# A change to a kernel

A Trainium2 kernel in raw Bass. Each change is traced through the code before it is run; then its result is given, and at the end why.

## The inputs

From the reference program:

~~~python
kernel_name = 'mk_hybrid_d1_jaxref_r8_9f1d19'
~~~

The reference program's inputs, by name, type and shape:

~~~text
L0_attn_a_x: float32 [4, 512, 256]
L0_attn_a_Wq: float32 [256, 256]
L0_attn_a_bq: float32 [256]
L0_attn_a_Wk: float32 [256, 256]
L0_attn_a_bk: float32 [256]
L0_attn_a_Wv: float32 [256, 256]
L0_attn_a_bv: float32 [256]
L0_attn_a_Wo: float32 [256, 256]
L0_attn_a_bo: float32 [256]
L0_attn_b_Wv: float32 [256, 256]
L0_attn_b_Wg: float32 [256, 256]
L0_attn_b_bg: float32 [256]
L0_attn_b_Wq: float32 [256, 256]
L0_attn_b_bq: float32 [256]
L0_attn_b_Wo: float32 [256, 256]
L0_ffn_W1: float32 [1024, 256]
L0_ffn_W2: float32 [256, 1024]
L0_ffn_W3: float32 [1024, 256]
~~~

## The kernel

This version passes the check below. Parts that the changes do not touch are left out, as marked.

~~~python
from contextlib import ExitStack
import concourse.bass as bass
from concourse import mybir
F32 = mybir.dt.float32
F32R = mybir.dt.float32r
ALU = mybir.AluOpType
ACT = mybir.ActivationFunctionType
AX = mybir.AxisListType
P = 128
BATCH, SEQ, D = 4, 512, 256
HEADS, HD = 16, 16
HID = 1024
TT = SEQ // P
KD = D // P
GROUPS = 4
GH = HEADS // GROUPS
FT = HID // P
SLOTS = GROUPS * TT * GH
AHEAD = 25
TURN = 15
OUT_PE, OUT_ADD = (5, 10), (9, 14)
LN_PE = (18, 20)
STAT_AT, NORM_AT = (40, 41, 42, 43), (53, 54, 55, 56)
LN_LATER = 42
QK_PE, QK_OUT, RING_IN = (21, 25, 29, 33), (25, 29, 33, 37), (26, 30, 34, 49)
V_PE, V_PLACE = (38, 42), (48, 49, 57)
QUIET = (SLOTS - AHEAD + 3) // 4 * 4
SPLIT_AT = (41, 42, 43, 44, 45, 46, 47, 54, 57, 59, 61, 63)
OUT_SLOT = 2
LAG = 2
QROWS = 4 * HD
MROW = 96
DMA = 16
EPS = 1e-5
DECAY = 0.95
MSCALE = float((1.0 - DECAY) ** 0.5)
QI, KI = 0, 1
def build(nc, x, wq, wk, wv, wo, bqk_d, bv, bo, mv_, mg, mq, bgq_d, mo, w1, w2, w3, ident_d, had_d, out):
    ctx = ExitStack()
    with ctx:
        def sb(name, shape, dt=F32):
            return ctx.enter_context(nc.sbuf_tensor(name, shape, dt))
        def sem(name):
            return ctx.enter_context(nc.semaphore(name))
        X = sb("X", [P, BATCH * TT, D])
        XNs = sb("XNs", [P, TT, D])
        xf = sb("xf", [P, KD, SEQ])
        xTh = sb("xTh", [P, 2, KD, SEQ], F32R)
        xTl = sb("xTl", [P, 2, KD, SEQ], F32R)
        ring = sb("ring", [P, GROUPS, 2, GH, SEQ], F32R)
        PR = sb("PR", [P, 8, SEQ])
        Vp = sb("Vp", [P, TT, HEADS, 2 * HD])
        vst = sb("vst", [P, TT, D])
        qf = sb("qf", [P, 2, SEQ])
        qh = sb("qh", [P, 2, SEQ], F32R)
        ql = sb("ql", [P, 2, SEQ], F32R)
        OT = sb("OT", [P, SEQ // 32, 32])
# ... lines 58 to 63 left out
        WOh = sb("WOh", [P, GROUPS, D], F32R)
        WOl = sb("WOl", [P, GROUPS, D], F32R)
        bqk = sb("bqk", [P, 4])
# ... lines 67 to 79 left out
        eps = sb("eps", [P, BATCH * TT])
        mhalf = sb("mhalf", [P, BATCH * TT])
        decay = sb("decay", [P, 1])
        spare = sb("spare", [P, 1])
        credit = sb("credit", [P, 1])
        PS = ctx.enter_context(nc.psum_tensor("PS", [P, 8, SEQ], F32))
        OB, MB = PS[:, 6, :], PS[:, 7, :]
        qscr = nc.dram_tensor("qk_scratch", [BATCH, 2, 2, 2, HD, HEADS // 2, SEQ], F32, kind="Internal").ap()
        mscr = nc.dram_tensor("max_scratch", [GROUPS, 2 * GH * TT, P // 32, 32], F32, kind="Internal").ap()
        wscr = nc.dram_tensor("weight_scratch", [4, P, KD * HID], F32, kind="Internal").ap()
        W_UP, W_LIN, W_DOWN, W_MEM = range(4)
        def parts(slot):
            v = ring[:, slot, :, :, :].rearrange("p a h n -> p a (h n)")
            return v[:, 0, :], v[:, 1, :]
        def quarter(slot, i):
            return tuple(v[:, i * SEQ:(i + 1) * SEQ] for v in parts(slot))
        x_in = [sem(f"x_in{b}") for b in range(BATCH)]
        wqk_in, wv_in, wo_in, bias_in, ident_in, const_in = (sem(n) for n in ("wqk_in", "wv_in", "wo_in", "bias_in",
                                                                          "ident_in", "const_in"))
        w2_in = sem("w2_in")
        fill_in = [sem(f"fill_in{g}") for g in range(GROUPS)]
        zero_done, one_done, pool_init, whi_done, wlo_done, had_ready, had_copied, fly_done = (
            sem(n) for n in ("zero_done", "one_done", "pool_init", "whi_done", "wlo_done", "had_ready",
                             "had_copied", "fly_done"))
        bst_done, mom_done, veps_done, rstd_done, xns_ready, lnT_ready, x_f, x_hi, x_lo = (
            sem(n) for n in ("bst_done", "mom_done", "veps_done", "rstd_done", "xns_ready", "lnT_ready", "x_f", "x_hi",
                             "x_lo"))
        qk_ready, qk_f, qk_hi, qk_lo, v_ready, v_copied, vp_ready, bo_added = (
            sem(n) for n in ("qk_ready", "qk_f", "qk_hi", "qk_lo", "v_ready", "v_copied", "vp_ready", "bo_added"))
        scr_out = [sem("scr_out0"), sem("scr_out1")]
        ring_in = [sem(f"ring_in{g}") for g in range(GROUPS)]
        s1_ready, max_done, mh_done, ml_done, mt_ready, mscr_out = (
            sem(n) for n in ("s1_ready", "max_done", "mh_done", "ml_done", "mt_ready", "mscr_out"))
        mrow_in = [sem(f"mrow_in{g}") for g in range(GROUPS)]
        st_ready, exp_done, av_done, ot_done, rec_done, otn_done, aof_ready, aoh_done, aol_done, wo_ready, x_done = (
            sem(n) for n in ("st_ready", "exp_done", "av_done", "ot_done", "rec_done", "otn_done", "aof_ready",
                             "aoh_done", "aol_done", "wo_ready", "x_done"))
        scr_w = [sem(f"scr_w{g}") for g in range(4)]
        w_in = [sem(f"w_in{g}") for g in range(4)]
        lhi_done, llo_done, mem_hi, mem_lo = (sem(n) for n in ("lhi_done", "llo_done", "mem_hi", "mem_lo"))
        g_ready, u_ready, sg_done, hf_done, hh_done, hl_done, y_ready = (
            sem(n) for n in ("g_ready", "u_ready", "sg_done", "hf_done", "hh_done", "hl_done", "y_ready"))
        bg_ready, bq_ready, bv_ready, bsg_done, bsq_done, bst2_done, scan_done, load_done, lh_done, ll_done = (
            sem(n) for n in ("bg_ready", "bq_ready", "bv_ready", "bsg_done", "bsq_done", "bst2_done", "scan_done",
                             "load_done", "lh_done", "ll_done"))
        out_done = sem("out_done")
        def windows(eng, slot, tail):
            for k in range(TURN):
                slot(0, k, True, False)
            with eng.Fori(0, BATCH - 1) as b:
                for k in range(TURN, SLOTS):
                    slot(b, k, False, False)
                for k in range(TURN):
                    slot(b + 1, k, False, False)
            for k in range(TURN, SLOTS):
                slot(BATCH - 1, k, False, True)
            tail(BATCH)
        block = ctx.enter_context(nc.Block())
        @block.sync
        def _(sp):
# ... lines 140 to 146 left out
            sp.dma_start(ident[:, :], ident_d).then_inc(ident_in, DMA)
            sp.dma_start(bqk[:, :], bqk_d).then_inc(bias_in, DMA)
            sp.dma_start(PR[:, 0:4, :].rearrange("p a (u n) -> p (a u) n", n=D),
                         w2.rearrange("(f p) n -> p f n", p=P)).then_inc(w2_in, DMA)
            sp.dma_start(had[:, :], had_d).then_inc(w2_in, DMA)
            sp.dma_start(vst[:, :, :], wo.rearrange("g p n -> p g n")).then_inc(wo_in, DMA)
            def constant_rows(g):
                sp.dma_start(ring[QROWS:MROW, g, :, :, :].rearrange("p a h n -> p (a h) n").bitcast(F32),
                             OTn[0:MROW - QROWS, :, :].rearrange("p a c -> p (a c)").unsqueeze(1)
                             .broadcast_to([MROW - QROWS, 2 * GH, SEQ])).then_inc(fill_in[g], DMA)
                sp.dma_start(ring[MROW:MROW + 2, g, KI, :, :].bitcast(F32),
                             AOf[0:2, :].unsqueeze(1).broadcast_to([2, GH, SEQ])).then_inc(fill_in[g], DMA)
# ... lines 159 to 166 left out
            def scratch_out(b, n):
                sp.wait_ge(qk_lo, 4 * b + n + 1)
                mt, qk = n // 2, n % 2
                for part, t in ((0, qh), (1, ql)):
                    sp.dma_start(qscr[b, qk, part, mt, :, :, :].rearrange("r h n -> (r h) n"),
                                 t[:, n % 2, :].bitcast(F32)).then_inc(scr_out[n % 2], DMA)
            def ring_load(b, g, only=None):
                mt, h0 = g // 2, GH * (g % 2)
                for qk in (QI, KI) if only is None else (only,):
                    sp.wait_ge(scr_out[qk], 2 * DMA * (2 * b + mt + 1))
                    for a in range(2):
                        dst = ring[32 * a:32 * a + 32, g, qk, :, :].rearrange("p h n -> p (h n)").bitcast(F32)
                        if qk == QI:
                            src = qscr[b, qk, a, mt, :, h0:h0 + GH, :].rearrange("r h n -> r (h n)")
                            src = src.unsqueeze(0).broadcast_to([2, HD, GH * SEQ])
                        else:
                            src = qscr[b, qk, :, mt, :, h0:h0 + GH, :].rearrange("a r h n -> a r (h n)")
                        sp.dma_start(dst, src).then_inc(ring_in[g], DMA)
            def max_rows(b, g):
                sp.wait_ge(mt_ready, 4 * b + g + 1)
                sp.dma_start(mscr[g, :, :, :].rearrange("k c n -> c k n"), mT[:, :]).then_inc(mscr_out, DMA)
                sp.wait_ge(mscr_out, DMA * (4 * b + g + 1))
                sp.dma_start(ring[MROW:MROW + 2, g, QI, :, :].rearrange("p h n -> p (h n)").bitcast(F32),
                             mscr[g, :, :, :].rearrange("(a k) c n -> a (k c n)", a=2)).then_inc(mrow_in[g], DMA)
            def weights_in(w):
                sp.wait_ge(st_ready, SLOTS * (BATCH - 1) + 16 * (w + 1))
                sp.wait_ge(scr_w[w], (4 if w == W_MEM else 1) * DMA)
                sp.dma_start(parts(w)[1].bitcast(F32), wscr[w, :, :]).then_inc(w_in[w], DMA)
            def layout(w, j, k, src):
                sp.dma_start(wscr[w, :, j * SEQ:(j + k) * SEQ].rearrange("p (k n) -> p k n", k=KD),
                             src.rearrange("(k p) n -> p k n", p=P)).then_inc(scr_w[w], DMA)
# ... lines 198 to 211 left out
            def slot(b, k, first, last):
                g, i = k // 16, k % 16
                if k == 1 and not first:
                    sp.wait_ge(st_ready, SLOTS * b)
                    ring_load(b, 3)
                if i == 9 and not (last and g == 3):
                    max_rows(b + (g + 1) // GROUPS, (g + 1) % GROUPS)
                if first and k == 10:
                    layout(W_UP, 0, 4, w1)
                    layout(W_LIN, 0, 4, w3)
                if first and k == TURN - 1:
                    for j, src in enumerate((mv_, mg, mq, mo)):
                        layout(W_MEM, j, 1, src)
                if not last:
                    if k in QK_OUT:
                        scratch_out(b + 1, QK_OUT.index(k))
                    if k in RING_IN:
                        g1, qk = ((0, QI), (0, KI), (1, None), (2, None))[RING_IN.index(k)]
                        sp.wait_ge(st_ready, SLOTS * b + 16 * (g1 + 1))
                        ring_load(b + 1, g1, qk)
                elif k in (19, 33, 49):
                    weights_in(g - 1)
# ... lines 234 to 240 left out
        def _(pe):
            def mm(dst, lhsT, rhs, start, stop):
                return nc.tensor.matmul(dst, lhsT, rhs, start=start, stop=stop, skip_group_check=True)
            def split_mm(dst, pairs, start=True, stop=True):
                n = 3 * len(pairs)
                ops = [(l, r) for ll, lh, rl, rh in pairs for l, r in ((ll, rh), (lh, rl), (lh, rh))]
                for i, (l, r) in enumerate(ops):
                    last = mm(dst, l, r, start and i == 0, stop and i == n - 1)
                return last
            def ln_transpose(L, dt, bank):
                for t in range(TT):
                    last = nc.tensor.transpose(bank[:, t * P:(t + 1) * P], XNs[:, t, dt * P:(dt + 1) * P], ident[:, :])
                last.then_inc(lnT_ready, 1)
            def xt(par, kt):
                return xTl[:, par, kt, :], xTh[:, par, kt, :]
            def project_qk(b, n, part, bank=MB):
                w, m = n % 2, n // 2 * P
                ops = [(1, 1, 0), (1, 1, 1), (0, 1, 0), (0, 1, 1), (0, 0, 0), (0, 0, 1)]
                if n == 0 and part == 2:
                    pe.wait_ge(x_lo, 2 * (b + 1))
                for i in (2 * part, 2 * part + 1):
                    lo, r, kt = ops[i]
                    lhsT = (WAl if lo else WAh)[:, w, kt, m:m + P]
                    last = mm(bank, lhsT, xt(0, kt)[r], i == 0, i == 5)
                if part == 2:
                    last.then_inc(qk_ready, 1)
            def project_v(b, half, part, bank=MB):
                ops = [(t, kt, l, w) for t in range(2) for kt in range(KD) for l, w in ((0, WAh), (1, WAl), (1, WAh))]
                for i in range(4 * part, 4 * part + 4):
                    t, kt, l, w = ops[i]
                    tok = (2 * half + t) * P
                    last = mm(bank[:, t * D:(t + 1) * D], xt(0, kt)[l][:, tok:tok + P], w[:, 2, kt, :],
                              i % 6 == 0, i % 6 == 5)
                if part == 2:
                    last.then_inc(v_ready, 1)
            def out_projection(b, half, part):
                for t in range(2):
                    ts = slice((2 * half + t) * P, (2 * half + t + 1) * P)
                    last = split_mm(MB[:, t * D:(t + 1) * D],
                                    [(AOl[:, part, ts], AOh[:, part, ts], WOl[:, part, :], WOh[:, part, :])],
                                    part == 0 and t == 0, part == GROUPS - 1)
                if part == 3:
                    last.then_inc(wo_ready, 1)
            def score_qk(b, kk, fresh=False, first=False):
                g, i = kk // 16, kk % 16
                j, t = i // TT, i % TT
                if i == 0:
                    pe.wait_ge(ring_in[g], 4 * DMA * (b + 1))
                    if fresh or first:
                        pe.wait_ge(fill_in[g], 2 * DMA)
                if not (fresh and kk < 3):
                    pe.wait_ge(max_done, SLOTS * b + (kk and kk - 2))
                mm(PS[:, 3 + kk % 3, :], ring[0:MROW, g, QI, j, t * P:(t + 1) * P], ring[0:MROW, g, KI, j, :],
                   True, True).then_inc(s1_ready, 1)
            def score_kq(b, k, first):
                g, i = k // 16, k % 16
                if first and k == 0:
                    pe.wait_ge(v_copied, 2)
                kt, j = i // GH, i % GH
                if i == 0:
                    pe.wait_ge(mrow_in[g], DMA * (b + 1))
                if not (first and k < 3):
                    pe.wait_ge(exp_done, SLOTS * b + (k and k - 2))
                mm(PS[:, k % 3, :], ring[0:MROW + 2, g, KI, j, kt * P:(kt + 1) * P], ring[0:MROW + 2, g, QI, j, :],
                   True, True).then_inc(st_ready, 1)
            def weigh_values(b, g, kt, first=False):
                s = 4 * b + g
                pe.wait_ge(exp_done, 16 * s + 4 * kt + 4)
                if kt == 0:
                    pe.wait_ge(vp_ready, s + 1)
                    if not first:
                        pe.wait_ge(ot_done, s)
                for j in range(GH):
                    last = mm(OB[32 * j:32 * j + 32, :], Vp[:, kt, GH * g + j, :], PR[:, (4 * kt + j) % 8, :],
                              kt == 0, kt == TT - 1)
                last.then_inc(av_done, 1)
            pe.wait_ge(ident_in, DMA)
            pe.wait_ge(xns_ready, 1)
            for dt in range(KD):
                ln_transpose(0, dt, PS[:, dt, :])
            pe.wait_ge(wlo_done, 3)
            pe.wait_ge(x_hi, 2)
            for n in range(4):
                if n == 2:
                    pe.wait_ge(w2_in, 2 * DMA)
                    for j in range(FT // 2):
                        last = mm(PS[:, (0, 1, 6, 7)[j], :], had[:, :], PR[:, j, :], True, True)
                    last.then_inc(had_ready, 1)
                for part in range(3):
                    project_qk(0, n, part, PS[:, 2 + n, :])
            pe.wait_ge(had_copied, 1)
            for half in range(2):
                for part in range(3):
                    project_v(0, half, part, PS[:, half, :])
            pe.wait_ge(qk_f, 4)
            for kk in range(AHEAD):
                score_qk(0, kk, True)
            def slot(b, k, first, last):
                g, i = k // 16, k % 16
                score_kq(b, k, first)
                if first and k == TURN - 1:
                    pe.wait_ge(fill_in[GROUPS - 1], 2 * DMA)
                if i % 4 == (2 if last and k >= QUIET else 1):
                    if i > 3:
                        weigh_values(b, g, i // 4 - 1, first and g == 0)
                    elif g:
                        weigh_values(b, g - 1, TT - 1, first and g == 1)
                    elif not first:
                        weigh_values(b - 1, GROUPS - 1, TT - 1)
                kk = k + AHEAD
                if kk < SLOTS:
                    score_qk(b, kk, False, first)
                elif not last:
                    score_qk(b + 1, kk - SLOTS)
                if not first and (OUT_PE[0] <= k < OUT_PE[0] + 4 or OUT_PE[1] <= k < OUT_PE[1] + 4):
                    if k == OUT_PE[0]:
                        pe.wait_ge(aol_done, 4 * b)
                        pe.wait_ge(v_copied, 2 * b + 2)
                    if k == OUT_PE[0] + 3:
                        pe.wait_ge(aol_done, 4 * b + 1)
                    half = int(k >= OUT_PE[1])
                    if k == OUT_PE[1]:
                        pe.wait_ge(x_done, 2 * b - 1)
                    out_projection(b - 1, half, k - OUT_PE[half])
                if k == LN_PE[0] + LN_LATER * last:
                    pe.wait_ge(xns_ready, b + 2)
                    ln_transpose(b + 1, 0, MB)
                if k == LN_PE[1] + LN_LATER * last:
                    pe.wait_ge(x_f, 2 * b + 3)
                    ln_transpose(b + 1, 1, MB)
                if not last:
                    for n, k0 in enumerate(QK_PE):
                        if k == k0 and n == 0:
                            pe.wait_ge(x_hi, 2 * b + 4)
                        elif k == k0:
                            pe.wait_ge(qk_f, 4 * b + 4 + n)
                        if k0 <= k < k0 + 3:
                            project_qk(b + 1, n, k - k0)
                    for half, k0 in enumerate(V_PE):
                        if k == k0 and half == 0:
                            pe.wait_ge(qk_f, 4 * b + 8)
                        elif k == k0:
                            pe.wait_ge(v_copied, 2 * b + 3)
                        if k0 <= k < k0 + 3:
                            project_v(b + 1, half, k - k0)
            def tail(b):
                weigh_values(b - 1, GROUPS - 1, TT - 1)
                pe.wait_ge(x_f, 2 * b + 2)
                pe.wait_ge(max_done, SLOTS * b)
                for g in range(GROUPS):
# ... lines 391 to 399 left out
            windows(pe, slot, tail)
            def ffn_chunk(p, n, f0, par, last, left=None):
                w1h, w1l = (v.rearrange("p (k n) -> p k n", k=KD) for v in parts(W_UP))
                w3h, w3l = (v.rearrange("p (k n) -> p k n", k=KD) for v in parts(W_LIN))
                w2h, w2l = (v.rearrange("p (f n) -> p f n", f=FT) for v in parts(W_DOWN))
                def down(f):
                    if f == 0:
                        pe.wait_ge(x_done, 2 * (n + BATCH))
                    pe.wait_ge(hl_done, FT * f0 + f + 1)
                    for t in range(TT):
                        ts = slice(t * P, (t + 1) * P)
                        last_ = split_mm(PS[:, 4 + t // 2, t % 2 * D:(t % 2 + 1) * D],
                                         [(AOl[:, f % 4, ts], AOh[:, f % 4, ts], w2l[:, f, :], w2h[:, f, :])],
                                         f == 0 and t % 2 == 0, f == FT - 1)
                        if f == FT - 1 and t % 2:
                            last_.then_inc(y_ready, 1)
                pe.wait_ge(x_lo, 2 * (n + BATCH + 1))
                for f in range(FT):
                    fs = slice(f * P, (f + 1) * P)
# ... lines 419 to 432 left out
            def memory_phase():
                wh, wl = (v.rearrange("p (w k n) -> p w k n", w=4, k=KD) for v in parts(W_MEM))
                tiles = ((1, bg_ready), (0, bv_ready), (2, bq_ready))
                def products(par, m, w, x_lo_part, x_hi_part, ready=None):
                    ms_ = slice(m * P, (m + 1) * P)
                    ops = [(wt[:, w, k, ms_], xTh[:, par, k, :]) for k in range(KD) for wt in (wl, wh)] * x_hi_part
                    ops += [(wh[:, w, k, ms_], xTl[:, par, k, :]) for k in range(KD)] * x_lo_part
                    for i, (l, r) in enumerate(ops):
                        last = mm(PS[:, 3 * m + w, :], l, r, i == 0 and x_hi_part, i == len(ops) - 1 and x_lo_part)
                    if ready:
                        last.then_inc(ready, 1)
                def load_out(c, m):
                    pe.wait_ge(ll_done, KD * c + m + 1)
                    for t in range(TT):
                        ts = slice(t * P, (t + 1) * P)
                        last = split_mm(PS[:, 6 + t // 2, t % 2 * D:(t % 2 + 1) * D],
                                        [(AOl[:, m, ts], AOh[:, m, ts], wl[:, 3, m, :], wh[:, 3, m, :])],
                                        m == 0 and t % 2 == 0, m == KD - 1)
                        if m == KD - 1 and t % 2:
                            last.then_inc(y_ready, 1)
                pe.wait_ge(x_lo, 2 * (2 * BATCH + 1))
                for w, ready in tiles:
                    products(0, 0, w, True, True, ready)
                pe.wait_ge(x_done, 4 * BATCH)
                for c in range(BATCH):
                    n = BATCH + c
                    for w, ready in tiles:
                        if w == 2:
                            pe.wait_ge(xns_ready, n + BATCH + 2)
                            for dt in range(KD):
                                ln_transpose(n + 1, dt, PS[:, 6 + dt, :])
                        products(c % 2, 1, w, True, True, ready)
                    pe.wait_ge(x_f, 2 * (n + BATCH + 2))
                    load_out(c, 0)
                    if c < BATCH - 1:
                        pe.wait_ge(x_hi, 2 * (n + BATCH + 2))
                        for w, _ in tiles:
                            products(1 - c % 2, 0, w, False, True)
                    if c < BATCH - 1:
                        load_out(c, 1)
                        pe.wait_ge(x_lo, 2 * (n + BATCH + 2))
                        for w, ready in tiles:
                            products(1 - c % 2, 0, w, True, False, ready)
                return lambda: load_out(BATCH - 1, 1)
            pe.wait_ge(llo_done, 3 * 4)
            with pe.Fori(0, 2) as i:
                for cc in range(2):
                    ffn_chunk(0, 2 * i + cc, 2 * i + cc, cc, False)
            pe.wait_ge(mem_lo, 4)
            last_load_out = memory_phase()
            for c in range(BATCH):
                ffn_chunk(2, 2 * BATCH + c, BATCH + c, c % 2, c == BATCH - 1, last_load_out if c == 0 else None)
        @block.scalar
        def _(act):
            def hi(dst, src, scale=1.0):
                return nc.scalar.activation(dst, src, ACT.Copy, scale=scale)
            def ln_evacuate(L, dt, bank, fresh=False):
                act.wait_ge(lnT_ready, 2 * L + dt + 1)
                if not fresh:
                    act.wait_ge(x_lo, 2 * L - 1 + dt)
                hi(xf[:, dt, :], bank).then_inc(x_f, 1)
            def ln_hi(L, dt, par):
                act.wait_ge(x_f, 2 * L + dt + 1)
                hi(xTh[:, par, dt, :], xf[:, dt, :]).then_inc(x_hi, 1)
            def qk_evacuate(b, n, bank=MB, fresh=False):
                act.wait_ge(qk_ready, 4 * b + n + 1)
                if not fresh:
                    act.wait_ge(qk_lo, 4 * b + n - 1)
                nc.scalar.activation(qf[:, n % 2, :], bank, ACT.Identity, bias=bqk[:, n:n + 1]).then_inc(qk_f, 1)
            def qk_split(b, n, fresh=False):
                act.wait_ge(qk_f, 4 * b + n + 1)
                if not fresh:
                    act.wait_ge(scr_out[n % 2], 2 * DMA * (2 * b + n // 2))
                hi(qh[:, n % 2, :], qf[:, n % 2, :]).then_inc(qk_hi, 1)
            def v_evacuate(b, half, bank=MB, fresh=False):
                act.wait_ge(v_ready, 2 * b + half + 1)
                if not fresh:
                    act.wait_ge(vp_ready, 4 * b)
                hi(vst[:, 2 * half:2 * half + 2, :].rearrange("p t n -> p (t n)"), bank).then_inc(v_copied, 1)
            act.wait_ge(wqk_in, 2 * DMA)
            for i in range(2):
                hi(WAh[:, i, :, :].rearrange("p k n -> p (k n)"), qf[:, i, :]).then_inc(whi_done, 1)
            act.wait_ge(wv_in, DMA)
            hi(WAh[:, 2, :, :].rearrange("p k n -> p (k n)"), xf[:, 0, :]).then_inc(whi_done, 1)
            act.wait_ge(wlo_done, 3)
            for dt in range(KD):
                ln_evacuate(0, dt, PS[:, dt, :], True)
                ln_hi(0, dt, 0)
            act.wait_ge(bias_in, DMA)
            for n in range(4):
                if n == 2:
                    act.wait_ge(had_ready, 1)
                    for j in range(FT // 2):
                        last = hi(PR[:, j, :], PS[:, (0, 1, 6, 7)[j], :], 1.0 / HID ** 0.5)
                    last.then_inc(had_copied, 1)
                qk_evacuate(0, n, PS[:, 2 + n, :], n < 2)
                qk_split(0, n, n < 2)
            act.wait_ge(wo_in, DMA)
            hi(WOh[:, :, :].rearrange("p g n -> p (g n)"), vst[:, :, :].rearrange("p t n -> p (t n)")).then_inc(whi_done, 1)
            act.wait_ge(wlo_done, 4)
            for half in range(2):
                v_evacuate(0, half, PS[:, half, :], True)
            act.wait_ge(fly_done, 3)
            def slot(b, k, first, last):
                g, i = k // 16, k % 16
                act.wait_ge(st_ready, SLOTS * b + k + 1)
                if k % 4 == 0 and not (first and k < 8):
                    act.wait_ge(av_done, 16 * b + k // 4 - 1)
                if k == 4 and first:
                    act.wait_ge(scr_w[W_DOWN], DMA)
                nc.scalar.activation(PR[:, k % 8, :], PS[:, k % 3, :], ACT.Exp, scale=HD ** -0.5).then_inc(exp_done, 1)
                if i == OUT_SLOT + 4 and not (first and g == 0):
                    act.wait_ge(aof_ready, 4 * b + g)
                    hi(AOh[:, (g - 1) % GROUPS, :], AOf[:, :]).then_inc(aoh_done, 1)
                for dt in range(KD):
                    if k == LN_PE[dt] + LN_LATER * last:
                        ln_evacuate(b + 1, dt, MB)
                    if k == LN_PE[dt] + LN_LATER * last + 1:
                        ln_hi(b + 1, dt, 0)
                if not last:
                    for n, k0 in enumerate(QK_PE):
                        if k == k0 + 2:
                            qk_evacuate(b + 1, n)
                        if k == k0 + 3:
                            qk_split(b + 1, n)
                    if k - 2 in V_PE:
                        v_evacuate(b + 1, V_PE.index(k - 2))
            def tail(b):
                act.wait_ge(aof_ready, 4 * b)
                hi(AOh[:, GROUPS - 1, :], AOf[:, :]).then_inc(aoh_done, 1)
            windows(act, slot, tail)
            def ffn_chunk(n, f0, par, last):
                for f in range(FT):
                    act.wait_ge(g_ready, FT * f0 + f + 1)
                    nc.scalar.activation(PR[:, f % 2, :], PS[:, f % 2, :], ACT.Silu).then_inc(sg_done, 1)
                    act.wait_ge(hf_done, FT * f0 + f + 3)
                    hi(AOh[:, f % 4, :], PR[:, 2 + f % 2, :]).then_inc(hh_done, 1)
                    if f == 5 and not last:
                        for dt in range(KD):
                            ln_evacuate(n + BATCH + 1, dt, PS[:, 6 + dt, :])
                            ln_hi(n + BATCH + 1, dt, 1 - par)
            def mem_chunk(n, par):
                c0 = n - BATCH
                def sigmoid(dst, bank, bias, ready, m, done):
                    act.wait_ge(ready, KD * c0 + m + 1)
                    nc.scalar.activation(dst, bank, ACT.Sigmoid, bias=bias).then_inc(done, 1)
                def gate(m):
                    sigmoid(PR[:, m, :], PS[:, 3 * m + 1, :], bgq[:, m:m + 1], bg_ready, m, bsg_done)
                def query(m):
                    sigmoid(PR[:, 2 + m, :], PS[:, 3 * m + 2, :], bgq[:, 2 + m:3 + m], bq_ready, m, bsq_done)
                def load_hi(m):
                    act.wait_ge(load_done, KD * c0 + m + 1)
                    hi(AOh[:, m, :], PR[:, 4 + m, :]).then_inc(lh_done, 1)
                gate(0)
                query(0)
# ... lines 588 to 604 left out
        def _(dve):
            def pause():
                nc.vector.memset(spare[:, :], 0.0)
            def tile_statistics(x_tile, column):
                return nc.vector.bn_stats(bst[:, column, :], X[:, x_tile, :])
            def moments(n0, count, n):
                dve.wait_ge(bst_done, n)
                pause()
                for t in range(count):
                    last = nc.vector.bn_aggr(mom[:, n0 + t, :], bst[:, n0 + t, :])
                last.then_inc(mom_done, 1)
            def statistics(X0, n0, count, n):
                for t in range(count):
                    last = tile_statistics(X0 + t, n0 + t)
                last.then_inc(bst_done, 1)
                moments(n0, count, n)
            def normalise_tile(x_tile, column, t):
                return nc.vector.tensor_scalar(XNs[:, t, :], X[:, x_tile, :], mom[:, bass.ds(column, 1), 0],
                                               rstd[:, bass.ds(column, 1)], ALU.subtract, ALU.mult)
            def normalise(X0, n0, L, fresh=False):
                if not fresh:
                    dve.wait_ge(lnT_ready, 2 * L)
                for t in range(TT):
                    last = normalise_tile(X0 + t, n0 + t, t)
                last.then_inc(xns_ready, 1)
            def lo(dst, src, h):
                return nc.vector.tensor_tensor(dst, src, h.bitcast(F32), ALU.subtract)
            nc.vector.memset(AOf[:, :], 1.0).then_inc(one_done, 1)
            nc.vector.memset(OTn[:, :, :], 0.0).then_inc(zero_done, 1)
            nc.vector.memset(decay[:, :], DECAY)
            dve.wait_ge(x_in[0], DMA)
            statistics(0, 0, TT, 1)
            for i in range(3):
                if i == 2:
                    dve.wait_ge(rstd_done, 1)
                    normalise(0, 0, 0, True)
                dve.wait_ge(whi_done, i + 1)
                raw = xf[:, 0, :] if i == 2 else qf[:, i, :]
                lo(WAl[:, i, :, :].rearrange("p k n -> p (k n)"), raw, WAh[:, i, :, :].rearrange("p k n -> p (k n)"))\
                    .then_inc(wlo_done, 1)
            for dt in range(KD):
                dve.wait_ge(x_hi, dt + 1)
                lo(xTl[:, 0, dt, :], xf[:, dt, :], xTh[:, 0, dt, :]).then_inc(x_lo, 1)
            for n in range(4):
                if n == 2:
                    for b in range(1, BATCH):
                        dve.wait_ge(x_in[b], DMA)
                    statistics(TT, TT, (BATCH - 1) * TT, 2)
                dve.wait_ge(qk_hi, n + 1)
                lo(ql[:, n % 2, :], qf[:, n % 2, :], qh[:, n % 2, :]).then_inc(qk_lo, 1)
            def row_max(b, kk):
                dve.wait_ge(s1_ready, SLOTS * b + kk + 1)
                nc.vector.tensor_reduce(mxr[:, kk // 16 % 2, kk % 16:kk % 16 + 1], PS[:, 3 + kk % 3, :], AX.X, ALU.max)\
                    .then_inc(max_done, 1)
            def split_max(b, g, fresh=False):
                s, m = 4 * b + g, mxr[:, g % 2, :]
                dve.wait_ge(max_done, 16 * s + 16)
                nc.vector.tensor_scalar(ms[:, 0, :].bitcast(F32R), m, -1.0, None, ALU.mult).then_inc(mh_done, 1)
                dve.wait_ge(mh_done, s + 1)
                nc.vector.scalar_tensor_tensor(ms[:, 1, :], m, -1.0, ms[:, 0, :], ALU.mult, ALU.subtract)\
                    .then_inc(ml_done, 1)
            def transpose_max(s, first=False):
                dve.wait_ge(ml_done, s + 1)
                if not first:
                    dve.wait_ge(mscr_out, DMA * s)
                nc.vector.transpose(mT[:, :], ms[:, :, :].rearrange("p a k -> p (a k)")).then_inc(mt_ready, 1)
            def maxima(b, kk, fresh=False):
                row_max(b, kk)
                if kk % 16 == 15:
                    split_max(b, kk // 16)
                    transpose_max(4 * b + kk // 16, fresh)
            for kk in range(AHEAD):
                maxima(0, kk, True)
                if kk == 15:
                    dve.wait_ge(whi_done, 4)
                    lo(WOl[:, :, :].rearrange("p g n -> p (g n)"), vst[:, :, :].rearrange("p t n -> p (t n)"),
                       WOh[:, :, :].rearrange("p g n -> p (g n)")).then_inc(wlo_done, 1)
            def outputs(s, step):
                if step == 0:
                    dve.wait_ge(av_done, 4 * s)
                    nc.vector.transpose(OT[:, :, :].rearrange("p a c -> p (a c)"), OB).then_inc(ot_done, 1)
                elif step == 1:
                    dve.wait_ge(ot_done, s)
                    nc.vector.reciprocal(rec[:, :], OT[:, :, HD]).then_inc(rec_done, 1)
                elif step == 2:
                    dve.wait_ge(otn_done, s)
                    dve.wait_ge(aol_done, s)
                    nc.vector.transpose(AOf[:, :], OTn[:, :, :].rearrange("p a c -> p (a c)")).then_inc(aof_ready, 1)
            def w_split(w, i):
                if i == 0:
                    dve.wait_ge(w_in[w], DMA)
                h, raw = quarter(w, i)
                nc.vector.tensor_copy(h, raw.bitcast(F32)).then_inc(lhi_done, 1)
                if w != W_UP:
                    dve.wait_ge(lhi_done, 4 * w + i + 1)
                    lo(raw, raw.bitcast(F32), h).then_inc(llo_done, 1)
            def add_attention(b, half, bank=MB):
                dve.wait_ge(wo_ready, 2 * b + half + 1)
                dve.wait_ge(bo_added, b + 1)
                v = X[:, bass.ds(TT * b + 2 * half, 2), :].rearrange("p t n -> p (t n)")
                nc.vector.tensor_tensor(v, v, bank, ALU.add).then_inc(x_done, 1)
            def slot(b, k, first, last):
                g, i = k // 16, k % 16
                kk = k + AHEAD
                if k in OUT_ADD and not first:
                    add_attention(b - 1, OUT_ADD.index(k))
                if first and k == TURN - 1:
                    dve.wait_ge(fill_in[GROUPS - 1], 2 * DMA)
                if OUT_SLOT <= i < OUT_SLOT + 3 and not (first and g == 0):
                    outputs(4 * b + g, i - OUT_SLOT)
                if kk < SLOTS:
                    maxima(b, kk)
                elif not last:
                    maxima(b + 1, kk - SLOTS)
                if k == TURN and not last:
                    normalise(TT * (b + 1), TT * (b + 1), b + 1)
                if last:
                    if k in STAT_AT:
                        t = STAT_AT.index(k)
                        if t == 0:
                            dve.wait_ge(x_done, 2 * b)
                        done = tile_statistics(t, t)
                        if t == TT - 1:
                            done.then_inc(bst_done, 1)
                    if k == STAT_AT[-1] + 1:
                        moments(0, TT, 3)
                    if k in NORM_AT:
                        t = NORM_AT.index(k)
                        if t == 0:
                            dve.wait_ge(rstd_done, 3)
                            dve.wait_ge(lnT_ready, 2 * BATCH)
                        done = normalise_tile(t, t, t)
                        if t == TT - 1:
                            done.then_inc(xns_ready, 1)
                if last and k in SPLIT_AT:
                    w_split(*divmod(SPLIT_AT.index(k), 4))
            def tail(b):
                for step in range(3):
                    outputs(4 * b, step)
                for half in range(2):
                    add_attention(b - 1, half, PS[:, (7, 5)[half], :])
            dve.wait_ge(rstd_done, 2)
            windows(dve, slot, tail)
            def prepare(n, X0):
                statistics(X0, 0, TT, n + 4)
            def ffn_chunk(n, f0, c4, X0, last, split_mem=False, prepared=False):
                for f in range(FT):
                    dve.wait_ge(u_ready, FT * f0 + f + 1)
# ... lines 753 to 755 left out
                    dve.wait_ge(hh_done, FT * f0 + f + 1)
                    lo(AOl[:, f % 4, :], PR[:, 2 + f % 2, :], AOh[:, f % 4, :]).then_inc(hl_done, 1)
                    if f == 1 and not last and not prepared:
                        dve.wait_ge(x_done, 2 * (n + BATCH))
# ... lines 760 to 764 left out
                    if split_mem and f == 5:
                        dve.wait_ge(w_in[W_MEM], DMA)
                        h, raw = (v[:, bass.ds(n * SEQ, SEQ)] for v in parts(W_MEM))
                        nc.vector.tensor_copy(h, raw.bitcast(F32)).then_inc(mem_hi, 1)
                    if split_mem and f == 6:
                        dve.wait_ge(mem_hi, n + 1)
                        lo(raw, raw.bitcast(F32), h).then_inc(mem_lo, 1)
                add_output(n, c4, 4)
            def add_output(n, c4, bank):
                for half in range(2):
                    dve.wait_ge(y_ready, 2 * n + half + 1)
                    v = X[:, bass.ds(c4 + 2 * half, 2), :].rearrange("p t n -> p (t n)")
                    nc.vector.tensor_tensor(v, v, PS[:, bank + half, :], ALU.add).then_inc(x_done, 1)
            def mem_chunk(n, c4, X0, X1):
                c0 = n - BATCH
                for m in range(KD):
# ... lines 781 to 795 left out
                    dve.wait_ge(lh_done, KD * c0 + m + 1)
                    lo(AOl[:, m, :], store, AOh[:, m, :]).then_inc(ll_done, 1)
                    if m:
                        dve.wait_ge(x_done, 2 * (n + BATCH))
# ... lines 800 to 802 left out
            def following(i, cc):
                return TT * (2 * i + 1) if cc == 0 else 2 * TT * (1 - i)
# ... lines 805 to 816 left out
        def _(pool):
            def reciprocal_deviation(n0, count, n):
                pool.wait_ge(mom_done, n)
                nc.gpsimd.tensor_tensor(veps[:, n0:n0 + count], mom[:, n0:n0 + count, 1], eps[:, n0:n0 + count], ALU.add)\
                    .then_inc(veps_done, 1)
                pool.wait_ge(veps_done, n)
                nc.gpsimd.tensor_tensor(rstd[:, n0:n0 + count], veps[:, n0:n0 + count], mhalf[:, n0:n0 + count], ALU.pow)\
                    .then_inc(rstd_done, 1)
            def lo(dst, src, h):
                return nc.gpsimd.tensor_tensor(dst, src, h.bitcast(F32), ALU.subtract)
            def x_lo_part(L, dt, par):
                pool.wait_ge(x_hi, 2 * L + dt + 1)
                lo(xTl[:, par, dt, :], xf[:, dt, :], xTh[:, par, dt, :]).then_inc(x_lo, 1)
            def qk_lo_part(b, n):
                pool.wait_ge(qk_hi, 4 * b + n + 1)
                lo(ql[:, n % 2, :], qf[:, n % 2, :], qh[:, n % 2, :]).then_inc(qk_lo, 1)
            def place_values(b, g, fresh=False):
                pool.wait_ge(v_copied, 2 * b + 2)
                if not fresh:
                    pool.wait_ge(av_done, 16 * b + 4 * g - 12)
                cs = slice(g * GH * HD, (g + 1) * GH * HD)
                nc.gpsimd.tensor_tensor(Vp[:, :, GH * g:GH * (g + 1), 0:HD],
                                        vst[:, :, cs].rearrange("p t (h c) -> p t h c", c=HD),
                                        bvt[:, cs].rearrange("p (h c) -> p h c", c=HD).unsqueeze(1)
                                        .broadcast_to([P, TT, GH, HD]), ALU.add).then_inc(vp_ready, 1)
            def divide(s):
                pool.wait_ge(rec_done, s)
                nc.gpsimd.tensor_tensor(OTn[:, :, 0:HD], OT[:, :, 0:HD],
                                        rec[:, :].unsqueeze(2).broadcast_to([P, SEQ // 32, HD]), ALU.mult)\
                    .then_inc(otn_done, 1)
            def output_lo(s, g):
                pool.wait_ge(aoh_done, s)
                lo(AOl[:, g, :], AOf[:, :], AOh[:, g, :]).then_inc(aol_done, 1)
            def add_bo(b):
                v = X[:, bass.ds(TT * b, TT), :]
                nc.gpsimd.tensor_tensor(v, v, bot[:, :].unsqueeze(1).broadcast_to([P, TT, D]), ALU.add).then_inc(bo_added, 1)
            nc.gpsimd.memset(mhalf[:, :], -0.5)
            nc.gpsimd.memset(eps[:, :], EPS).then_inc(pool_init, 1)
            nc.gpsimd.memset(Vp[:, :, :, HD:HD + 1], 1.0).then_inc(pool_init, 1)
            nc.gpsimd.memset(Vp[:, :, :, HD + 1:], 0.0).then_inc(hf_done, 2)
            pool.wait_ge(pool_init, 2)
            reciprocal_deviation(0, TT, 1)
            pool.wait_ge(had_copied, 1)
            for st in range(3):
                r = 1 << st
                src, dst = (PR[:, 4 * h:4 * h + 4, :].rearrange("p a n -> p (a n)")
                            .rearrange("p (m u r) -> p m u r", u=2, r=r * D) for h in (st % 2, 1 - st % 2))
                if st:
                    pool.wait_ge(fly_done, st)
                nc.gpsimd.tensor_tensor(dst[:, :, 0, :], src[:, :, 0, :], src[:, :, 1, :], ALU.add)
                nc.gpsimd.tensor_tensor(dst[:, :, 1, :], src[:, :, 0, :], src[:, :, 1, :], ALU.subtract).then_inc(fly_done, 1)
            pool.wait_ge(const_in, 3 * DMA)
            for g in range(GROUPS):
                place_values(0, g, True)
            reciprocal_deviation(TT, (BATCH - 1) * TT, 2)
            pool.wait_ge(xns_ready, 1)
            add_bo(0)
            def slot(b, k, first, last):
                g, i = k // 16, k % 16
                if first and k == TURN - 1:
                    pool.wait_ge(fill_in[GROUPS - 1], 2 * DMA)
                if i == OUT_SLOT + 1 and not (first and g == 0):
                    divide(4 * b + g)
                if k == OUT_SLOT + 4 and not first:
                    output_lo(4 * b, GROUPS - 1)
                if k == 9 and not first:
                    place_values(b, GROUPS - 1)
                if k == 50 and not last:
                    pool.wait_ge(xns_ready, b + 2)
                    add_bo(b + 1)
                if k == STAT_AT[-1] + 2 and last:
                    reciprocal_deviation(0, TT, 3)
                for dt in range(KD):
                    if k == LN_PE[dt] + LN_LATER * last + 1:
                        x_lo_part(b + 1, dt, 0)
                if k > 16 and i == OUT_SLOT + 4:
                    output_lo(4 * b + k // 16, k // 16 - 1)
                if not last:
                    if k - 3 in QK_PE:
                        qk_lo_part(b + 1, QK_PE.index(k - 3))
                    if k in V_PLACE:
                        place_values(b + 1, V_PLACE.index(k))
                if last and k in SPLIT_AT[:4]:
                    n = SPLIT_AT.index(k)
                    pool.wait_ge(lhi_done, n + 1)
                    h, raw = quarter(W_UP, n)
                    lo(raw, raw.bitcast(F32), h).then_inc(llo_done, 1)
            nc.gpsimd.memset(credit[:, :], 0.0).then_inc(aol_done, 1)
            def tail(b):
                divide(4 * b)
                output_lo(4 * b, GROUPS - 1)
            windows(pool, slot, tail)
            def prepare(n, par):
                reciprocal_deviation(0, TT, n + 4)
                for dt in range(KD):
                    x_lo_part(n + BATCH + 1, dt, 1 - par)
# ... lines 913 to 918 left out
def kernel(**inputs):
# ... lines 920 to 927 left out
    bqk = np.stack([a["attn_a_bq"][order].reshape(KD, P), a["attn_a_bk"][order].reshape(KD, P)], 1).reshape(2 * KD, P).T
# ... lines 929 to 940 left out
    args = {k: nc.dram_tensor(f"in_{k}", v.shape, mb.dt.from_np(v.dtype), kind="ExternalInput").ap()
            for k, v in arrays.items()}
    args["out"] = nc.dram_tensor("out_0", [BATCH, SEQ, D], F32, kind="ExternalOutput").ap()
# ... lines 944 to 947 left out
~~~

## The check

Each version is built for the chip and then run in the instruction-level simulator with its race detector on. The run must end, and the outputs must be finite and agree with the reference within bounds. A version can fail by a data race, a semaphore race, a deadlock, NaN or inf, wrong values, a read of memory that it has not written, or a refusal by the build. The simulator fills memory that was never written with NaN and refuses most reads of bytes that still belong to an earlier tile.

## Change 1, to the kernel above

~~~diff
--- before.py
+++ after.py
@@ -98,6 +98,7 @@
                                                                           "ident_in", "const_in"))
         w2_in = sem("w2_in")
         fill_in = [sem(f"fill_in{g}") for g in range(GROUPS)]
+        wol_done = sem("wol_done")
         zero_done, one_done, pool_init, whi_done, wlo_done, had_ready, had_copied, fly_done = (
             sem(n) for n in ("zero_done", "one_done", "pool_init", "whi_done", "wlo_done", "had_ready",
                              "had_copied", "fly_done"))
@@ -323,6 +324,7 @@
             for n in range(4):
                 if n == 2:
                     pe.wait_ge(w2_in, 2 * DMA)
+                    pe.wait_ge(x_f, 2)
                     for j in range(FT // 2):
                         last = mm(PS[:, (0, 1, 6, 7)[j], :], had[:, :], PR[:, j, :], True, True)
                     last.then_inc(had_ready, 1)
@@ -333,6 +335,7 @@
                 for part in range(3):
                     project_v(0, half, part, PS[:, half, :])
             pe.wait_ge(qk_f, 4)
+            pe.wait_ge(qk_hi, 4)
             for kk in range(AHEAD):
                 score_qk(0, kk, True)
             def slot(b, k, first, last):
@@ -486,23 +489,20 @@
         def _(act):
             def hi(dst, src, scale=1.0):
                 return nc.scalar.activation(dst, src, ACT.Copy, scale=scale)
-            def ln_evacuate(L, dt, bank, fresh=False):
+            def ln_evacuate(L, dt, bank):
                 act.wait_ge(lnT_ready, 2 * L + dt + 1)
-                if not fresh:
-                    act.wait_ge(x_lo, 2 * L - 1 + dt)
+                act.wait_ge(x_lo, 2 * L - 1 + dt)
                 hi(xf[:, dt, :], bank).then_inc(x_f, 1)
             def ln_hi(L, dt, par):
                 act.wait_ge(x_f, 2 * L + dt + 1)
                 hi(xTh[:, par, dt, :], xf[:, dt, :]).then_inc(x_hi, 1)
-            def qk_evacuate(b, n, bank=MB, fresh=False):
+            def qk_evacuate(b, n):
                 act.wait_ge(qk_ready, 4 * b + n + 1)
-                if not fresh:
-                    act.wait_ge(qk_lo, 4 * b + n - 1)
-                nc.scalar.activation(qf[:, n % 2, :], bank, ACT.Identity, bias=bqk[:, n:n + 1]).then_inc(qk_f, 1)
-            def qk_split(b, n, fresh=False):
+                act.wait_ge(qk_lo, 4 * b + n - 1)
+                nc.scalar.activation(qf[:, n % 2, :], MB, ACT.Identity, bias=bqk[:, n:n + 1]).then_inc(qk_f, 1)
+            def qk_split(b, n):
                 act.wait_ge(qk_f, 4 * b + n + 1)
-                if not fresh:
-                    act.wait_ge(scr_out[n % 2], 2 * DMA * (2 * b + n // 2))
+                act.wait_ge(scr_out[n % 2], 2 * DMA * (2 * b + n // 2))
                 hi(qh[:, n % 2, :], qf[:, n % 2, :]).then_inc(qk_hi, 1)
             def v_evacuate(b, half, bank=MB, fresh=False):
                 act.wait_ge(v_ready, 2 * b + half + 1)
@@ -516,8 +516,8 @@
             hi(WAh[:, 2, :, :].rearrange("p k n -> p (k n)"), xf[:, 0, :]).then_inc(whi_done, 1)
             act.wait_ge(wlo_done, 3)
             for dt in range(KD):
-                ln_evacuate(0, dt, PS[:, dt, :], True)
-                ln_hi(0, dt, 0)
+                act.wait_ge(lnT_ready, dt + 1)
+                hi(xTh[:, 0, dt, :], PS[:, dt, :]).then_inc(x_hi, 1)
             act.wait_ge(bias_in, DMA)
             for n in range(4):
                 if n == 2:
@@ -525,11 +525,13 @@
                     for j in range(FT // 2):
                         last = hi(PR[:, j, :], PS[:, (0, 1, 6, 7)[j], :], 1.0 / HID ** 0.5)
                     last.then_inc(had_copied, 1)
-                qk_evacuate(0, n, PS[:, 2 + n, :], n < 2)
-                qk_split(0, n, n < 2)
+                act.wait_ge(qk_ready, n + 1)
+                if n > 1:
+                    act.wait_ge(scr_out[n % 2], 2 * DMA)
+                nc.scalar.activation(qh[:, n % 2, :], PS[:, 2 + n, :], ACT.Identity, bias=bqk[:, n:n + 1]).then_inc(qk_hi, 1)
             act.wait_ge(wo_in, DMA)
             hi(WOh[:, :, :].rearrange("p g n -> p (g n)"), vst[:, :, :].rearrange("p t n -> p (t n)")).then_inc(whi_done, 1)
-            act.wait_ge(wlo_done, 4)
+            act.wait_ge(wol_done, 1)
             for half in range(2):
                 v_evacuate(0, half, PS[:, half, :], True)
             act.wait_ge(fly_done, 3)
@@ -642,15 +644,25 @@
                 raw = xf[:, 0, :] if i == 2 else qf[:, i, :]
                 lo(WAl[:, i, :, :].rearrange("p k n -> p (k n)"), raw, WAh[:, i, :, :].rearrange("p k n -> p (k n)"))\
                     .then_inc(wlo_done, 1)
+            dve.wait_ge(wlo_done, 3)
             for dt in range(KD):
                 dve.wait_ge(x_hi, dt + 1)
+                nc.vector.tensor_copy(xf[:, dt, :], PS[:, dt, :]).then_inc(x_f, 1)
+            for dt in range(KD):
+                dve.wait_ge(x_f, dt + 1)
                 lo(xTl[:, 0, dt, :], xf[:, dt, :], xTh[:, 0, dt, :]).then_inc(x_lo, 1)
             for n in range(4):
                 if n == 2:
                     for b in range(1, BATCH):
                         dve.wait_ge(x_in[b], DMA)
                     statistics(TT, TT, (BATCH - 1) * TT, 2)
+                if n == 0:
+                    dve.wait_ge(bias_in, DMA)
+                else:
+                    dve.wait_ge(qk_lo, n)
                 dve.wait_ge(qk_hi, n + 1)
+                nc.vector.tensor_scalar(qf[:, n % 2, :], PS[:, 2 + n, :], bqk[:, n:n + 1], None, ALU.add).then_inc(qk_f, 1)
+                dve.wait_ge(qk_f, n + 1)
                 lo(ql[:, n % 2, :], qf[:, n % 2, :], qh[:, n % 2, :]).then_inc(qk_lo, 1)
             def row_max(b, kk):
                 dve.wait_ge(s1_ready, SLOTS * b + kk + 1)
@@ -675,10 +687,6 @@
                     transpose_max(4 * b + kk // 16, fresh)
             for kk in range(AHEAD):
                 maxima(0, kk, True)
-                if kk == 15:
-                    dve.wait_ge(whi_done, 4)
-                    lo(WOl[:, :, :].rearrange("p g n -> p (g n)"), vst[:, :, :].rearrange("p t n -> p (t n)"),
-                       WOh[:, :, :].rearrange("p g n -> p (g n)")).then_inc(wlo_done, 1)
             def outputs(s, step):
                 if step == 0:
                     dve.wait_ge(av_done, 4 * s)
@@ -865,6 +873,9 @@
                     pool.wait_ge(fly_done, st)
                 nc.gpsimd.tensor_tensor(dst[:, :, 0, :], src[:, :, 0, :], src[:, :, 1, :], ALU.add)
                 nc.gpsimd.tensor_tensor(dst[:, :, 1, :], src[:, :, 0, :], src[:, :, 1, :], ALU.subtract).then_inc(fly_done, 1)
+            pool.wait_ge(whi_done, 4)
+            lo(WOl[:, :, :].rearrange("p g n -> p (g n)"), vst[:, :, :].rearrange("p t n -> p (t n)"),
+               WOh[:, :, :].rearrange("p g n -> p (g n)")).then_inc(wol_done, 1)
             pool.wait_ge(const_in, 3 * DMA)
             for g in range(GROUPS):
                 place_values(0, g, True)
~~~

### Trace

1. Hunks in order.
   - New semaphore `wol_done`.
   - PE: `wait_ge(x_f, 2)` before the Hadamard matmuls into banks 0, 1, 6, 7, and `wait_ge(qk_hi, 4)` before `score_qk`.
   - ACT: the helpers lose `fresh`, and `qk_evacuate` loses `bank`. The prologue writes `xTh` directly from PS banks 0, 1 and `qh` directly from banks 2..5. The wait on `wlo_done` 4 becomes `wol_done` 1.
   - DVE: copies banks 0, 1 to `xf` (`x_f`), adds the bias from banks 2..5 into `qf` (`qk_f`), and waits for `wlo_done` 3, `bias_in` and `qk_lo`. The `WOl` split at kk == 15 is removed.
   - Pool: waits for `whi_done` 4, then does the `WOl` split and increments `wol_done`.

2. Helpers. Is any caller left with the old signature? The visible callers are `ln_evacuate(b + 1, dt, MB)`, `ln_evacuate(n + BATCH + 1, dt, PS[:, 6 + dt, :])`, `qk_evacuate(b + 1, n)` and `qk_split(b + 1, n)`, and all fit. `MB` was the default bank. Part of `mem_chunk` is left out and is not guessed at. `wol_done` is defined in the enclosing scope before the engine blocks. Close to a hundred semaphores are in use, against the 256 on the core, of which some are reserved.

3. Banks 0, 1 at the start. PE transposes, and `lnT_ready` becomes 1, then 2. For dt=0 ACT waits for `lnT_ready` 1, reads bank 0 and raises `x_hi` to 1. DVE waits for `x_hi` 1 and reads bank 0. ACT may then be in bank 1, and DVE enters bank 1 only after `x_hi` 2. The Trainium skill's PSUM page makes two engines in one bank and quadrant an error even when both read; here the increment sits on ACT's read itself, so the reads are separated. The next writer is PE at n == 2. It has `x_hi` 2 from before the loop and now `x_f` 2, so both readers are finished. Banks 6 and 7 have no earlier user.

4. `xf` contents. `xf[:, 0, :]` first holds the raw V weight, read by ACT (`whi_done` 3) and by DVE's `lo` for i=2. DVE has waited for `whi_done` 3 and then takes `dve.wait_ge(wlo_done, 3)`, so the overwrite follows both reads. DVE's read back in `lo` has `wait_ge(x_f, dt + 1)`: values 1 and 2, both from DVE, with completion waited for rather than presumed from issue order. That same `lo` reads `xTh[:, 0, dt, :]`, covered by the earlier `x_hi` waits. `x_lo` reaches 2 and PE's wait for n=0, part 2 is met.

5. Banks 2..5.
   - n=0: ACT waits for `qk_ready` 1, having taken `bias_in`, writes `qh[:, 0]`, and `qk_hi` becomes 1. DVE waits for `bias_in` and `qk_hi` 1, writes `qf[:, 0]`, and `qk_f` becomes 1. It waits for that, then `lo` raises `qk_lo` to 1.
   - n=1: the same on slot 1, after `qk_lo` 1.
   - n=2: ACT waits for `scr_out[0]` 32. Those are the two DMAs of n=0, sent after `qk_lo` 1, so neither the DMA nor DVE still reads `qh[:, 0]`. DVE waits for `qk_lo` 2 and `qk_hi` 3, which carries `scr_out[0]` 32, so `ql[:, 0]` is free as well.
   - n=3: the same with `scr_out[1]`.

   ACT may read bank 3+n while DVE reads bank 2+n; these are different banks.

6. Does the first `qf` write collide with the weight halves kept there? ACT read them under `whi_done` 1 and 2, and DVE under `wlo_done` 1 and 2. DVE has waited for both sets before reaching the loop. That question is answered no.

7. Reuse of banks 2..5. `score_qk` writes banks 3, 4, 5 after `qk_f` 4 (DVE reads finished) and `qk_hi` 4 (ACT reads finished). `score_kq` uses banks 0, 1, 2. Bank 2 is released by the same waits, and banks 0, 1 by `wait_ge(v_copied, 2)`. Before that, `project_v` writes banks 0, 1 after `had_copied`.

8. Operands. `tensor_scalar(qf, PS, bqk[:, n:n + 1], None, ALU.add)` has one PSUM tensor, an fp32 [P, 1] scalar and an SBUF output, all from partition 0; the form with `None` is already used in `split_max`. ACT reads fp32 PSUM and writes float32r to SBUF. Pool's `lo` touches only `WOl`, `vst` and `WOh`, all in SBUF, as GpSimd requires. Values: `qh` rounds PS + bias, `qf` holds PS + bias in fp32, and `ql` is their difference. The sum of the parts still gives `qf`, even if ACT and DVE differed in a last bit. `xTh` and `xTl` behave alike.

9. `WOl` on Pool. `whi_done` 4 is raised by ACT's `WOh` write, after `wo_in`, so `vst` and `WOh` are complete. ACT overwrites `vst` only after `wol_done` 1. PE first reads `WOl` in `out_projection(0, ...)`, with b=1, after `wait_ge(v_copied, 4)`; every `v_copied` increment follows ACT's `wol_done` wait. That orders it.

10. What did the removed waits carry? DVE's `whi_done` 4 guarded only the removed read. ACT's `wlo_done` 4 also implied sixteen finished row maxima, but ACT's first exp waits for `st_ready` 1, which follows `mrow_in[0]` and hence those maxima. ACT's PR writes still have `fly_done` 3, and slot 4 still has `scr_w[W_DOWN]`. No visible wait asks for `wlo_done` 4. SP's left-out prologue lines are not guessed at.

11. Can the new waits form a cycle? PE at n == 2 needs `x_f` 2. That needs DVE past `wlo_done` 3 and `x_hi` 2, both available before PE's loop starts. DVE's statistics at n == 2 need only `x_in` and `bst_done`. ACT at n == 2 needs `had_ready`, then `scr_out`, which needs `qk_lo` 1. Pool finishes its butterflies after `had_copied` and waits for `whi_done` 4; ACT reaches that after n=3 without any Pool wait. Pool then raises `wol_done`, ACT evacuates V, and `v_copied` 2 frees `place_values`. `rstd_done` 2 follows, and DVE enters its windows. PE's scores need `qk_hi` 4, which ACT raises before waiting for Pool. No cycle appears.

12. Mixed writers of semaphores. `x_f` is raised to 2 by DVE, later by ACT. ACT's first increment needs `lnT_ready` 3, which needs `xns_ready` 2, raised by DVE in slot 15, long after both. `qk_f` goes to 4 on DVE, and ACT's fifth needs `qk_ready` 5, further down that chain. The waits for 2 and 4 cannot be met by ACT's later increments. For batch 1, `ln_evacuate` waits for `x_lo` 1, then 2, and `qk_evacuate` for `qk_lo` 3; both match the prologue counts.

13. Weighing. No fault was found. The riskiest new access is DVE's second read of banks 2..5 against PE's score writes, closed by `pe.wait_ge(qk_f, 4)` together with `pe.wait_ge(qk_hi, 4)`; for banks 0, 1 the closing line is `pe.wait_ge(x_f, 2)`. The remaining doubt is in left-out lines. The version is expected to pass.

Verdict before the run: it passes the check (chance of passing: 91 in 100).

### Result

The version passed the check.

## Why change 1 passed

A near version failed with a data race:

~~~text
PsumBankConflict: PSUM bank conflict (core 0): Activation READ(PS) and the earlier DVE READ(PS) both use PSUM bank 0, partitions 0-31, and nothing orders them: the earlier instruction is DVE instruction #20 and engine Activation is only synchronized with DVE instructions through #19.
Prior Instruction I-4243 : DVE TensorCopy wait:S[lnT_ready]>=1 out=[dt.float32@xf_set:[[1024, 128], [1, 512]]] in=[dt.float32@PS_set:[[4096, 128], [1, 512]]]  update:S[x_f]++1
Current Instruction I-3223 : ACT Activation wait:S[lnT_ready]>=1 out=[dt.float32r@xTh_set:[[2048, 128], [1, 512]]] in=[dt.float32@PS_set:[[4096, 128], [1, 512]], 0, 1, 0] func=ActivationFunctionType.Copy  update:S[x_hi]++1
~~~

From that version to this one:

~~~diff
--- before.py
+++ after.py
@@ -647,9 +647,8 @@
             dve.wait_ge(wlo_done, 3)
             for dt in range(KD):
-                dve.wait_ge(lnT_ready, dt + 1)
+                dve.wait_ge(x_hi, dt + 1)
                 nc.vector.tensor_copy(xf[:, dt, :], PS[:, dt, :]).then_inc(x_f, 1)
             for dt in range(KD):
                 dve.wait_ge(x_f, dt + 1)
-                dve.wait_ge(x_hi, dt + 1)
                 lo(xTl[:, 0, dt, :], xf[:, dt, :], xTh[:, 0, dt, :]).then_inc(x_lo, 1)
             for n in range(4):
@@ -662,8 +661,7 @@
                 else:
                     dve.wait_ge(qk_lo, n)
-                dve.wait_ge(qk_ready, n + 1)
+                dve.wait_ge(qk_hi, n + 1)
                 nc.vector.tensor_scalar(qf[:, n % 2, :], PS[:, 2 + n, :], bqk[:, n:n + 1], None, ALU.add).then_inc(qk_f, 1)
                 dve.wait_ge(qk_f, n + 1)
-                dve.wait_ge(qk_hi, n + 1)
                 lo(ql[:, n % 2, :], qf[:, n % 2, :], qh[:, n % 2, :]).then_inc(qk_lo, 1)
             def row_max(b, kk):
~~~

The easiest place to break is the pair of prologue reads of one PSUM bank. ACT reads `PS[:, dt, :]` into `xTh` and DVE reads the same bank into `xf`. In this version DVE first takes `dve.wait_ge(x_hi, dt + 1)`, and `x_hi` is incremented by ACT's own read, so that read has finished before DVE enters the bank.

The near version had `dve.wait_ge(lnT_ready, dt + 1)` there. Its message shows the DVE TensorCopy I-4243 and the ACT Activation I-3223, both with `wait:S[lnT_ready]>=1`, both reading bank 0, and nothing between them. Waiting for the same producer orders each reader after PE, not one after the other.

The message states the rule, and the Trainium skill's PSUM page agrees: two engines in one bank and quadrant conflict even when both read. It measured errors and wrong data on trn2 for ScalarE and VectorE reads together.

The bias reads of banks 2 to 5 had the same shape, with `qk_ready` where this version waits for `qk_hi`. The message names only bank 0; a conflict there in the near version is likely, not run.

PE's reuse is closed by `pe.wait_ge(x_f, 2)` for banks 0 and 1 and, for banks 2 to 5, by `pe.wait_ge(qk_f, 4)` with `pe.wait_ge(qk_hi, 4)`.

The trace in hindsight. The forecast was right. Step 3 decided it: it asked whether ACT and DVE could read bank 0 together and closed that with `x_hi`, incremented on ACT's own read. Step 5 carried the same check through banks 2 to 5. Recounted: `x_hi` 1 and 2, `scr_out[0]` 32 at n=2, `v_copied` 4 before `out_projection(0, ...)`, `x_lo` 1 and 2 and `qk_lo` 3 for batch 1. Step 13 ranked DVE's reads against PE's later score writes highest, while the near version broke on ACT against DVE, which steps 3 and 5 had closed. Steps 2 and 10 left `mem_chunk` and SP's prologue open; the pass shows no fault there in the simulator.

To carry over. When a change lets a second engine read a PSUM bank that another engine already reads, check that something orders the two reads, as a wait for a semaphore incremented by the other's read does here; a shared wait on the producer alone leaves the two reads unordered.
